# A change to a kernel

A Trainium2 kernel in Tile for eight cores. Each change is traced through the code before it is run; then its result is given, and at the end why.

## The inputs

From the reference program:

~~~python
kernel_name = 'mk_adaln_d1_jaxref_r8_333ef6'
~~~

The reference program's inputs, by name, type and shape, before any split over the cores:

~~~text
L0_attn_x: bfloat16 [16, 256, 128]
L0_attn_A_log: bfloat16 [64]
L0_attn_WB: bfloat16 [64, 128]
L0_attn_bB: bfloat16 [64]
L0_attn_WC: bfloat16 [64, 128]
L0_attn_bC: bfloat16 [64]
L0_attn_Wd: bfloat16 [1, 128]
L0_attn_bd: bfloat16 [1]
L0_attn_Wo: bfloat16 [128, 64]
L0_attn_bo: bfloat16 [128]
L0_ffn_centroids: bfloat16 [64, 128]
L0_ffn_expert_biases: bfloat16 [64]
L0_ffn_Ws_up: bfloat16 [128, 64]
L0_ffn_Ws_down: bfloat16 [64, 128]
L0_ffn_W_up: bfloat16 [64, 128, 64]
L0_ffn_W_down: bfloat16 [64, 64, 128]
L0_c: bfloat16 [16, 128]
L0_wmod: bfloat16 [128, 768]
~~~

## The kernel

This version passes the check below.

~~~python
import concourse.bass as bass
import concourse.tile as tile
from concourse import mybir
from concourse.masks import make_identity
F32 = mybir.dt.float32
BF16 = mybir.dt.bfloat16
ACT = mybir.ActivationFunctionType
ALU = mybir.AluOpType
AX = mybir.AxisListType
EPS_LN = 1e-5
EPS = 1e-6
def input_shard_spec():
    ax = ("core_a", "core_b", "hbm")
    return {"L0_attn_x": (ax, None, None), "L0_c": (ax, None)}
def kernel(tc, ins, outs):
    nc = tc.nc
    V, S, G, T = nc.vector, nc.scalar, nc.gpsimd, nc.tensor
    x = ins["L0_attn_x"]
    out = outs[0]
    ET = mybir.EngineType
    with (
        tc.tile_pool(name="w", bufs=1) as wp,
        tc.tile_pool(name="a", bufs=1) as ap,
        tc.tile_pool(name="dram", bufs=1, space=bass.MemoryType.DRAM) as dp,
        tc.tile_pool(name="pu", bufs=2, space=bass.MemoryType.PSUM) as pu,
        tc.tile_pool(name="px", bufs=1, space=bass.MemoryType.PSUM) as px,
        tc.tile_pool(name="pm", bufs=2, space=bass.MemoryType.PSUM) as pm,
        nc.allow_non_contiguous_dma("small weights"),
        tc.manual_schedule(engines={ET.PE, ET.Activation, ET.DVE, ET.Pool, ET.SP}),
    ):
        def sb(shape, dt, name):
            return wp.tile(shape, dt, name=name)
        def col(name):
            return ins[name].rearrange("(n o) -> n o", o=1)
        x_sb = sb([128, 2, 2, 128], BF16, "x_sb")
        xv = x.rearrange("b (c p j) d -> b p c (j d)", c=2, j=2)
        cT = sb([128, 2], BF16, "cT")
        wmod = sb([128, 768], BF16, "wmod")
        wstk = sb([128, 128], BF16, "wstk")
        wo = sb([128, 64], BF16, "wo")
        cols = sb([128, 5], BF16, "cols")
        eb1 = sb([1, 64], BF16, "eb1")
        wsu = sb([128, 64], BF16, "wsu")
        wsd = sb([64, 128], BF16, "wsd")
        wup = sb([128, 64, 64], BF16, "wup")
        wdn = sb([128, 32, 128], BF16, "wdn")
        wdn_src = ins["L0_ffn_W_down"].rearrange("(q a) f d -> (a f) q d", a=2)
        wup_src = ins["L0_ffn_W_up"].rearrange("e d f -> d e f")
        for b in range(2):
            nc.sync.dma_start(out=x_sb[b * 64:(b + 1) * 64, :, :, :].rearrange("p c j d -> p c (j d)"), in_=xv[b])
        nc.scalar.dma_start(out=cT[:], in_=ins["L0_c"].rearrange("b d -> d b"))
        nc.scalar.dma_start(out=wmod[:], in_=ins["L0_wmod"][:, :])
        nc.sync.dma_start(out=cols[:, 3:4], in_=ins["L0_attn_Wd"].rearrange("o n -> n o"))
        nc.sync.dma_start(out=wstk[0:64, :], in_=ins["L0_attn_WB"][:, :])
        nc.sync.dma_start(out=wstk[64:128, :], in_=ins["L0_ffn_centroids"][:, :])
        nc.sync.dma_start(out=cols[:, 4:5], in_=ins["L0_attn_bd"].rearrange("(o n) -> o n", o=1).to_broadcast([128, 1]))
        for a in range(2):
            nc.sync.dma_start(out=cols[a * 64:(a + 1) * 64, 0:1], in_=col("L0_attn_A_log"))
        for a in range(2):
            nc.sync.dma_start(out=cols[a * 64:(a + 1) * 64, 1:2], in_=col("L0_attn_bB"))
        nc.sync.dma_start(out=cols[:, 2:3], in_=col("L0_attn_bo"))
        nc.sync.dma_start(out=wo[:], in_=ins["L0_attn_Wo"][:, :])
        nc.sync.dma_start(out=eb1[:], in_=ins["L0_ffn_expert_biases"].rearrange("(o n) -> o n", o=1))
        nc.sync.dma_start(out=wsu[:], in_=ins["L0_ffn_Ws_up"][:, :])
        nc.sync.dma_start(out=wsd[:], in_=ins["L0_ffn_Ws_down"][:, :])
        for i in range(4):
            nc.sync.dma_start(out=wup[:, i * 16:(i + 1) * 16, :], in_=wup_src[:, i * 16:(i + 1) * 16, :])
        for i in range(2):
            nc.sync.dma_start(out=wdn[:, i * 16:(i + 1) * 16, :], in_=wdn_src[:, i * 16:(i + 1) * 16, :])
        S.preload_act_table_set("silu_and_others")
        idf = sb([128, 128], F32, "idf")
        make_identity(nc, idf[:])
        mhalf = sb([128, 2], F32, "mhalf")
        V.memset(mhalf[:], -0.5)
        ones1 = sb([1, 128], BF16, "ones1")
        V.memset(ones1[:], 1.0)
        cum = ap.tile([128, 257], F32, name="cum")
        V.memset(cum[:, 0:1], 0.0)
        idb = sb([128, 128], BF16, "idb")
        V.tensor_copy(out=idb[:], in_=idf[:])
        st1 = sb([128, 2, 2, 6], F32, "st1")
        mv1 = sb([128, 2, 2, 2], F32, "mv1")
        r1 = sb([128, 2, 2], F32, "r1")
        def stats(src, st, mv, r, c):
            for j in range(2):
                V.bn_stats(out=st[:, c, j, :], in_=src(j))
            for j in range(2):
                V.bn_aggr(out=mv[:, c, j, :], in_=st[:, c, j, :])
            V.tensor_scalar(out=r[:, c, :], in0=mv[:, c, :, 1], scalar1=EPS_LN, scalar2=None, op0=ALU.add)
            G.tensor_tensor(out=r[:, c, :], in0=r[:, c, :], in1=mhalf[:], op=ALU.pow)
        sc = sb([128, 2], F32, "sc")
        S.activation(sc[:], cT[:], ACT.Silu)
        S.preload_act_table_set("softplus")
        stats(lambda j: x_sb[:, 0, j, :], st1, mv1, r1, 0)
        hl = sb([128, 4], BF16, "hl")
        V.tensor_copy(out=hl[:, 0:2], in_=sc[:])
        V.tensor_sub(out=hl[:, 2:4], in0=sc[:], in1=hl[:, 0:2])
        stats(lambda j: x_sb[:, 1, j, :], st1, mv1, r1, 1)
        mb = pu.tile([128, 4, 256], F32, name="mb", tag="up")
        mod_ps = mb[:, 2, 0:24].rearrange("p (i k) -> p i k", i=6)
        for i in (1, 0, 2, 3, 4, 5):
            T.matmul(mod_ps[:, i, :], lhsT=wmod[:, i * 128:(i + 1) * 128], rhs=hl[:], start=True, stop=True)
        mod = sb([128, 6, 2], F32, "mod")
        mtmp = sb([128, 6, 4], F32, "mtmp")
        V.tensor_copy(out=mtmp[:], in_=mod_ps)
        V.tensor_add(out=mod[:], in0=mtmp[:, :, 0:2], in1=mtmp[:, :, 2:4])
        ca1 = sb([128, 2], F32, "ca1")
        V.tensor_scalar(out=ca1[:], in0=mod[:, 1, :], scalar1=1.0, scalar2=None, op0=ALU.add)
        colf = sb([128, 5], F32, "colf")
        V.tensor_copy(out=colf[:], in_=cols[:])
        wt_ps = pm.tile([128, 128], BF16, name="wt_ps", tag="m")
        T.transpose(wt_ps[:], wstk[:], idb[:])
        wbT = sb([128, 64], F32, "wbT")
        cen2 = sb([128, 2, 64], F32, "cen2")
        wdr = sb([128, 64], F32, "wdr")
        V.tensor_copy(out=wdr[:], in_=colf[:, 3:4].to_broadcast([128, 64]))
        S.copy(out=wbT[:], in_=wt_ps[:, 0:64])
        h1 = sb([128, 2, 2, 128], F32, "h1")
        h1T_ps = mb[:, 0:2, :].rearrange("p c (j b t) -> p c j b t", j=2, b=2)
        h1T = sb([128, 2, 2, 64, 2], F32, "h1T")
        for c in range(2):
            for j in range(2):
                V.tensor_scalar(out=h1[:, c, j, :], in0=x_sb[:, c, j, :], scalar1=mv1[:, c, j, 0:1], scalar2=r1[:, c, j:j + 1],
                                op0=ALU.subtract, op1=ALU.mult)
        db = pu.tile([128, 4, 256], F32, name="db", tag="up")
        dl_ps = db[:, 0, :]
        bt_ps = db[:, 2, :]
        for c in range(2):
            for j in range(2):
                T.transpose(mb[:, c, j * 128:(j + 1) * 128], h1[:, c, j, :], idf[:])
            V.tensor_scalar(out=h1T[:, 0, c].rearrange("p t j -> p j t"), in0=h1T_ps[:, c, :, 0, :],
                            scalar1=ca1[:, 0:1], scalar2=mod[:, 0, 0:1], op0=ALU.mult, op1=ALU.add)
            S.activation(h1T[:, 1, c].rearrange("p t j -> p j t"), h1T_ps[:, c, :, 1, :], ACT.Identity,
                         bias=mod[:, 0, 1:2], scale=ca1[:, 1:2])
            if c == 0:
                Ap = sb([128, 1], F32, "Ap")
                S.activation(Ap[:], colf[:, 0:1], ACT.Softplus)
            for b in range(2):
                T.matmul(dl_ps[b * 64:(b + 1) * 64, c * 128:(c + 1) * 128], lhsT=wdr[:],
                         rhs=h1T[:, b, c].rearrange("p t j -> p (t j)"), start=True, stop=True)
            for b in range(2):
                T.matmul(bt_ps[b * 64:(b + 1) * 64, c * 128:(c + 1) * 128], lhsT=wbT[:],
                         rhs=h1T[:, b, c].rearrange("p t j -> p (t j)"), start=True, stop=True)
        A = sb([128, 1], F32, "A")
        V.tensor_scalar(out=A[:], in0=Ap[:], scalar1=-1.0, scalar2=None, op0=ALU.mult)
        Ah = sb([128, 1], F32, "Ah")
        V.tensor_scalar(out=Ah[:], in0=Ap[:], scalar1=-0.5, scalar2=None, op0=ALU.mult)
        cb1 = sb([128, 2], F32, "cb1")
        G.tensor_scalar(out=cb1[:], in0=mod[:, 4, :], scalar1=1.0, scalar2=None, op0=ALU.add)
        gm = mod[:].rearrange("p (h i) b -> p h i b", h=2)[:, :, 2, :]
        gs = sb([128, 2, 2], F32, "gs")
        G.tensor_scalar(out=gs[:], in0=gm, scalar1=0.0, scalar2=2.0, op0=ALU.is_ge, op1=ALU.mult)
        G.tensor_scalar(out=gs[:], in0=gs[:], scalar1=-1.0, scalar2=None, op0=ALU.add)
        gx = sb([128, 2, 2], F32, "gx")
        G.tensor_tensor(out=gx[:], in0=gs[:], in1=gm, op=ALU.mult)
        G.tensor_scalar(out=gx[:], in0=gx[:], scalar1=0.25, scalar2=None, op0=ALU.max)
        gt = sb([128, 2, 2], F32, "gt")
        G.tensor_tensor(out=gt[:], in0=gs[:], in1=gx[:], op=ALU.mult)
        wos = sb([128, 2, 64], F32, "wos")
        for b in range(2):
            G.tensor_scalar(out=wos[:, b, :], in0=wo[:], scalar1=gt[:, 0, b:b + 1], scalar2=None, op0=ALU.mult)
        gabo = sb([128, 2], F32, "gabo")
        G.tensor_scalar(out=gabo[:], in0=gt[:, 0, :], scalar1=colf[:, 2:3], scalar2=None, op0=ALU.mult)
        bcol = sb([128, 2, 2, 64], F32, "bcol")
        G.tensor_copy(out=bcol[:, 0], in_=gabo[:].unsqueeze(2).to_broadcast([128, 2, 64]))
        G.tensor_copy(out=bcol[:, 1], in_=gt[:, 1, :].unsqueeze(2).to_broadcast([128, 2, 64]))
        woT_ps = mb[:, 3, 0:128]
        T.transpose(woT_ps, wos[:].rearrange("p b n -> p (b n)"), idf[:])
        gb_ps = mb[:, 3, 128:256]
        T.matmul(gb_ps, lhsT=bcol[:, 1].rearrange("p b t -> p (b t)"), rhs=idf[:], start=True, stop=True)
        x2_ps = [px.tile([128, 2, 128], F32, name=f"x2_ps{c}", tag=f"y{c}") for c in range(2)]
        for c in range(2):
            T.matmul(x2_ps[c][:], lhsT=idb[:], rhs=x_sb[:, c], start=True, stop=False, skip_group_check=True)
            T.matmul(x2_ps[c][:], lhsT=bcol[:, 0].rearrange("p b t -> p (b t)"), rhs=idf[:].unsqueeze(1).to_broadcast([128, 2, 128]),
                     start=False, stop=False, skip_group_check=True)
        def a_t(nm):
            return ap.tile([128, 256], F32, name=nm)
        dlt, th, E_, Ct, C2, t1, rd, z, ss = (a_t(n) for n in ("dlt", "th", "E_", "Ct", "C2", "t1", "rd", "z", "ss"))
        t2 = a_t("t2")
        Q = ap.tile([128, 2, 64, 2], F32, name="Q")
        cs = [slice(c * 128, (c + 1) * 128) for c in range(2)]
        for c in range(2):
            S.activation(dlt[:, cs[c]], dl_ps[:, cs[c]], ACT.Softplus, bias=colf[:, 4:5])
        S.preload_act_table_set("exp_and_others")
        for c in range(2):
            V.tensor_tensor_scan(out=cum[:, 1 + c * 128:129 + c * 128], data0=dlt[:, cs[c]], data1=dlt[:, cs[c]],
                                 initial=cum[:, c * 128:c * 128 + 1], op0=ALU.add, op1=ALU.bypass)
        iA = sb([128, 1], F32, "iA")
        V.tensor_scalar(out=iA[:], in0=A[:], scalar1=EPS, scalar2=None, op0=ALU.add)
        V.reciprocal(out=iA[:], in_=iA[:])
        woT = sb([128, 128], F32, "woT")
        V.tensor_copy(out=woT[:], in_=woT_ps)
        for c in range(2):
            S.activation(Ct[:, cs[c]], cum[:, cs[c]], ACT.Exp, scale=A[:])
            S.activation(th[:, cs[c]], dlt[:, cs[c]], ACT.Tanh, scale=Ah[:])
            S.activation(E_[:, cs[c]], dlt[:, cs[c]], ACT.Exp, scale=A[:])
            S.activation(C2[:, cs[c]], Ct[:, cs[c]], ACT.Square)
        S.preload_act_table_set("sigmoid_and_others")
        gbB = sb([128, 128], F32, "gbB")
        S.copy(out=gbB[:], in_=gb_ps)
        for i in range(2):
            S.copy(out=cen2[:, i, :], in_=wt_ps[:, 64:128])
        def scan_a(c):
            V.tensor_scalar(out=rd[:, cs[c]], in0=Ct[:, cs[c]], scalar1=EPS, scalar2=None, op0=ALU.add)
            V.reciprocal(out=rd[:, cs[c]], in_=rd[:, cs[c]])
            V.scalar_tensor_tensor(out=t1[:, cs[c]], in0=E_[:, cs[c]], scalar=1.0, in1=th[:, cs[c]], op0=ALU.add, op1=ALU.mult)
            V.tensor_scalar(out=t1[:, cs[c]], in0=t1[:, cs[c]], scalar1=1.0, scalar2=-1.0, op0=ALU.add, op1=ALU.add)
            V.scalar_tensor_tensor(out=t2[:, cs[c]], in0=bt_ps[:, cs[c]], scalar=colf[:, 1:2], in1=t1[:, cs[c]], op0=ALU.add, op1=ALU.mult)
        def scan_b(c):
            V.tensor_mul(out=z[:, cs[c]], in0=t2[:, cs[c]], in1=rd[:, cs[c]])
            V.tensor_tensor_scan(out=ss[:, cs[c]], data0=z[:, cs[c]], data1=z[:, cs[c]],
                                 initial=0.0 if c == 0 else ss[:, 127:128], op0=ALU.add, op1=ALU.bypass)
            V.scalar_tensor_tensor(out=Q[:, c].rearrange("p t j -> p (t j)"), in0=ss[:, cs[c]], scalar=iA[:], in1=C2[:, cs[c]],
                                   op0=ALU.mult, op1=ALU.mult)
            for j in range(2):
                for b in range(2):
                    T.matmul(x2_ps[c][b * 64:(b + 1) * 64, j, :], lhsT=Q[b * 64:(b + 1) * 64, c, :, j], rhs=woT[b * 64:(b + 1) * 64, :],
                             start=False, stop=(j == 1), skip_group_check=True)
        st2 = sb([128, 2, 2, 6], F32, "st2")
        mv2 = sb([128, 2, 2, 2], F32, "mv2")
        r2 = sb([128, 2, 2], F32, "r2")
        x2 = sb([128, 2, 2, 128], F32, "x2")
        h2 = sb([128, 2, 2, 128], F32, "h2")
        h2T = sb([128, 2, 2, 2, 64], F32, "h2T")
        h2Tb = sb([128, 2, 2, 2, 64], BF16, "h2Tb")
        def ln2_a(c):
            stats(lambda j: x2_ps[c][:, j, :], st2, mv2, r2, c)
            S.copy(out=x2[:, c], in_=x2_ps[c][:])
        def ln2_b(c):
            for j in range(2):
                V.tensor_scalar(out=h2[:, c, j, :], in0=x2_ps[c][:, j, :], scalar1=mv2[:, c, j, 0:1], scalar2=r2[:, c, j:j + 1],
                                op0=ALU.subtract, op1=ALU.mult)
            h2T_ps = pm.tile([128, 2, 2, 64], F32, name="h2T_ps", tag="m")
            for j in range(2):
                T.transpose(h2T_ps[:, j].rearrange("p b t -> p (b t)"), h2[:, c, j, :], idf[:])
            for b in range(2):
                V.tensor_scalar(out=h2T[:, c, :, b, :], in0=h2T_ps[:, :, b, :],
                                scalar1=cb1[:, b:b + 1], scalar2=mod[:, 3, b:b + 1], op0=ALU.mult, op1=ALU.add)
                S.activation(h2Tb[:, c, :, b, :], h2T_ps[:, :, b, :], ACT.Identity, bias=mod[:, 3, b:b + 1], scale=cb1[:, b:b + 1])
        sg = sb([128, 2, 2, 64], F32, "sg")
        m8 = sb([128, 2, 2, 8], F32, "m8")
        br = sb([128, 2, 2, 64], F32, "br")
        w_ = sb([128, 2, 2, 64], F32, "w_")
        ws = sb([128, 2, 2], F32, "ws")
        cw = sb([128, 2, 2, 64], BF16, "cw")
        cwT = sb([64, 2, 256], BF16, "cwT")
        cwd = [dp.tile([64, 256], BF16, name=f"cwd{c}") for c in range(2)]
        cwb = sb([128, 2, 32, 256], BF16, "cwb")
        def aff(c):
            af_ps = pm.tile([128, 2, 2, 64], F32, name="af_ps", tag="m")
            for j in range(2):
                T.matmul(af_ps[:, j], lhsT=h2T[:, c, j].rearrange("p b t -> p (b t)"), rhs=cen2[:], start=(j == 0), stop=False,
                         skip_group_check=True)
            T.matmul(af_ps[:, :, 1, :], lhsT=ones1[:], rhs=eb1[:].unsqueeze(1).to_broadcast([1, 2, 64]), start=False, stop=True,
                     skip_group_check=True)
            S.activation(sg[:, c], af_ps[:, :, 0, :], ACT.Sigmoid)
            return af_ps
        def route(c, af_ps):
            for j in range(2):
                V.max(out=m8[:, c, j, :], in_=af_ps[:, j, 1, :])
                V.match_replace(out=br[:, c, j, :], in_to_replace=m8[:, c, j, :], in_values=af_ps[:, j, 1, :], imm_value=-3.0e38)
            V.scalar_tensor_tensor(out=w_[:, c], in0=br[:, c], scalar=-2.0e38, in1=sg[:, c], op0=ALU.is_le, op1=ALU.mult)
            V.tensor_reduce(out=ws[:, c], in_=w_[:, c], axis=AX.X, op=ALU.add)
            V.tensor_scalar(out=ws[:, c], in0=ws[:, c], scalar1=1e-8, scalar2=None, op0=ALU.add)
            V.reciprocal(out=ws[:, c], in_=ws[:, c])
            for j in range(2):
                V.tensor_scalar(out=cw[:, c, j, :], in0=w_[:, c, j, :], scalar1=ws[:, c, j:j + 1], scalar2=None, op0=ALU.mult)
            cwT_ps = pm.tile([64, 2, 128], BF16, name="cwT_ps", tag="m")
            for j in range(2):
                T.transpose(cwT_ps[:, j, :], cw[:, c, j, :], idb[:])
            V.tensor_copy(out=cwT[:, c], in_=cwT_ps[:].rearrange("e j t -> e (j t)"))
            nc.sync.dma_start(out=cwd[c][:], in_=cwT[:, c])
            for q0 in range(0, 32, 8):
                for a in range(2):
                    src = cwd[c][:].rearrange("(o q a) t -> o q a t", a=2, o=1)[:, q0:q0 + 8, a, :]
                    nc.sync.dma_start(out=cwb[a * 64:(a + 1) * 64, c, q0:q0 + 8, :], in_=src.to_broadcast([64, 8, 256]))
        scan_a(0)
        scan_b(0)
        scan_a(1)
        ln2_a(0)
        scan_b(1)
        ln2_b(0)
        ln2_a(1)
        af0 = aff(0)
        route(0, af0)
        ln2_b(1)
        af1 = aff(1)
        S.preload_act_table_set("silu_and_others")
        mine = sb([128, 2, 2, 128], BF16, "mine")
        every = sb([128, 2, 8, 256], BF16, "every")
        sl = sb([128, 2, 33, 256], BF16, "sl")
        wup2 = wup[:].rearrange("p (q a) f -> p q (a f)", a=2)
        rhs = [h2Tb[:, c].rearrange("p j b t -> p (j b t)") for c in range(2)]
        y_ps = [px.tile([128, 2, 128], F32, name=f"y_ps{c}", tag=f"y{c}") for c in range(2)]
        def up(i):
            c, q0 = i // 8, (i % 8) * 4
            u = pu.tile([128, 4, 256], F32, name="u", tag="up")
            for q in range(4):
                T.matmul(u[:, q, :], lhsT=wup2[:, q0 + q, :], rhs=rhs[c], start=True, stop=True)
            S.activation(sl[:, c, q0:q0 + 4, :], u[:], ACT.Silu)
        def mul(i):
            c, q0 = i // 8, (i % 8) * 4
            V.tensor_mul(out=sl[:, c, q0:q0 + 4, :], in0=sl[:, c, q0:q0 + 4, :], in1=cwb[:, c, q0:q0 + 4, :])
        def down(i):
            c, q0 = i // 8, (i % 8) * 4
            for q in range(q0, q0 + 4):
                for j in range(2):
                    T.matmul(y_ps[c][:, j, :], lhsT=sl[:, c, q, j * 128:(j + 1) * 128], rhs=wdn[:, q, :], start=False,
                             stop=(q == 31 and j == 1), skip_group_check=True)
        def shared(c):
            ups = pm.tile([64, 256], F32, name="ups", tag="m")
            T.matmul(ups[:], lhsT=wsu[:], rhs=rhs[c], start=True, stop=True)
            S.activation(sl[0:64, c, 32, :], ups[:], ACT.Silu)
            for j in range(2):
                T.matmul(y_ps[c][:, j, :], lhsT=sl[0:64, c, 32, j * 128:(j + 1) * 128], rhs=wsd[:], start=(j == 0), stop=False,
                         skip_group_check=True)
        def finish(c):
            yg = ap.tile([128, 2, 128], F32, name="yg")
            V.tensor_tensor(out=yg[:], in0=y_ps[c][:], in1=gbB[:].unsqueeze(1).to_broadcast([128, 2, 128]), op=ALU.mult)
            V.tensor_add(out=mine[:, c], in0=yg[:], in1=x2[:, c])
        for i in range(2):
            up(i)
        route(1, af1)
        for i in range(2, 8):
            up(i)
        dn = 0
        shared(0)
        for i in range(8, 16):
            up(i)
            for _ in range(2):
                if dn <= i - 3:
                    mul(dn)
                    down(dn)
                    dn += 1
                    if dn == 8:
                        finish(0)
            if i == 9:
                shared(1)
        while dn < 16:
            mul(dn)
            down(dn)
            dn += 1
        finish(1)
        ov = out.rearrange("(r b) (c p j) d -> b c p r (j d)", b=2, c=2, j=2)
        for c in range(2):
            with tc.collective(replica_groups=[list(range(8))], shared_outs=[every[:, c]], sems=1) as cc:
                (recv,) = cc.sems
                cc.remote_dma_broadcast_einops(every[:, c], mine[:, c].rearrange("p j d -> p (j d)"), remote_sem=recv,
                                               repeat="R p f -> S p R f")
                cc.wait_inc(recv, 16, acquire=[every[:, c]])
            for b, eng in ((0, nc.sync), (1, nc.scalar)):
                eng.dma_start(out=ov[b, c], in_=every[b * 64:(b + 1) * 64, c])
~~~

## The check

Each version is built for the chip and then run in the instruction-level simulator with its race detector on. The run must end, and the outputs must be finite and agree with the reference within bounds. A version can fail by a data race, a semaphore race, a deadlock, NaN or inf, wrong values, a read of memory that it has not written, or a refusal by the build. The simulator fills memory that was never written with NaN and refuses most reads of bytes that still belong to an earlier tile. Tile gives a tile its slot at its first write; tiles of one tag take their slots in the order in which the code first writes them, while other ready work may be reordered; a deadlock over slots is found when the kernel is built.

## Change 1, to the kernel above

~~~diff
--- before.py
+++ after.py
@@ -38,7 +38,6 @@
         wmod = sb([128, 768], BF16, "wmod")
         wstk = sb([128, 128], BF16, "wstk")
         wo = sb([128, 64], BF16, "wo")
-        cols = sb([128, 5], BF16, "cols")
         eb1 = sb([1, 64], BF16, "eb1")
         wsu = sb([128, 64], BF16, "wsu")
         wsd = sb([64, 128], BF16, "wsd")
@@ -46,20 +45,23 @@
         wdn = sb([128, 32, 128], BF16, "wdn")
         wdn_src = ins["L0_ffn_W_down"].rearrange("(q a) f d -> (a f) q d", a=2)
         wup_src = ins["L0_ffn_W_up"].rearrange("e d f -> d e f")
+        cWd, cbd, cA, cbB, cbo = (sb([128, 1], BF16, n) for n in ("cWd", "cbd", "cA", "cbB", "cbo"))
+        def twice(t):
+            return t.rearrange("(b p) ... -> b p ...", b=2)
         for b in range(2):
-            nc.sync.dma_start(out=x_sb[b * 64:(b + 1) * 64, :, :, :].rearrange("p c j d -> p c (j d)"), in_=xv[b])
+            (nc.sync if b == 0 else nc.gpsimd).dma_start(out=x_sb[b * 64:(b + 1) * 64].rearrange("p c j d -> p c (j d)"), in_=xv[b])
         nc.scalar.dma_start(out=cT[:], in_=ins["L0_c"].rearrange("b d -> d b"))
         nc.scalar.dma_start(out=wmod[:], in_=ins["L0_wmod"][:, :])
-        nc.sync.dma_start(out=cols[:, 3:4], in_=ins["L0_attn_Wd"].rearrange("o n -> n o"))
         nc.sync.dma_start(out=wstk[0:64, :], in_=ins["L0_attn_WB"][:, :])
         nc.sync.dma_start(out=wstk[64:128, :], in_=ins["L0_ffn_centroids"][:, :])
-        nc.sync.dma_start(out=cols[:, 4:5], in_=ins["L0_attn_bd"].rearrange("(o n) -> o n", o=1).to_broadcast([128, 1]))
+        nc.sync.dma_start(out=cWd[:], in_=ins["L0_attn_Wd"].rearrange("o n -> n o"))
+        nc.sync.dma_start(out=cbd[:], in_=ins["L0_attn_bd"].rearrange("(o n) -> o n", o=1).to_broadcast([128, 1]))
         for a in range(2):
-            nc.sync.dma_start(out=cols[a * 64:(a + 1) * 64, 0:1], in_=col("L0_attn_A_log"))
+            nc.sync.dma_start(out=cA[a * 64:(a + 1) * 64, :], in_=col("L0_attn_A_log"))
+        nc.sync.dma_start(out=wo[:], in_=ins["L0_attn_Wo"][:, :])
         for a in range(2):
-            nc.sync.dma_start(out=cols[a * 64:(a + 1) * 64, 1:2], in_=col("L0_attn_bB"))
-        nc.sync.dma_start(out=cols[:, 2:3], in_=col("L0_attn_bo"))
-        nc.sync.dma_start(out=wo[:], in_=ins["L0_attn_Wo"][:, :])
+            nc.sync.dma_start(out=cbB[a * 64:(a + 1) * 64, :], in_=col("L0_attn_bB"))
+        nc.sync.dma_start(out=cbo[:], in_=col("L0_attn_bo"))
         nc.sync.dma_start(out=eb1[:], in_=ins["L0_ffn_expert_biases"].rearrange("(o n) -> o n", o=1))
         nc.sync.dma_start(out=wsu[:], in_=ins["L0_ffn_Ws_up"][:, :])
         nc.sync.dma_start(out=wsd[:], in_=ins["L0_ffn_Ws_down"][:, :])
@@ -70,6 +72,8 @@
         S.preload_act_table_set("silu_and_others")
         idf = sb([128, 128], F32, "idf")
         make_identity(nc, idf[:])
+        lneps = sb([128, 1], F32, "lneps")
+        V.memset(lneps[:], -13.815510557964274)
         mhalf = sb([128, 2], F32, "mhalf")
         V.memset(mhalf[:], -0.5)
         ones1 = sb([1, 128], BF16, "ones1")
@@ -91,60 +95,75 @@
         sc = sb([128, 2], F32, "sc")
         S.activation(sc[:], cT[:], ACT.Silu)
         S.preload_act_table_set("softplus")
+        h1 = [[sb([128, 128], F32, f"h1{c}{j}") for j in range(2)] for c in range(2)]
+        h1T = [[sb([128, 64, 2], F32, f"h1T{c}{b}") for b in range(2)] for c in range(2)]
+        hl = sb([128, 4], BF16, "hl")
+        mod = sb([128, 6, 2], F32, "mod")
+        mtmp = sb([128, 6, 4], F32, "mtmp")
+        ca1 = sb([128, 2], F32, "ca1")
+        mb = pu.tile([128, 2, 512], F32, name="mb", tag="up")
+        h1T_ps = [[mb[:, b, 0:128].rearrange("p (j t) -> p j t", j=2) for b in range(2)], None]
+        wt_ps = px.tile([128, 128], BF16, name="wt_ps", tag="y0")
+        mod_ps = px.tile([128, 6, 4], F32, name="mod_ps", tag="y1")
+        wbT = sb([128, 64], F32, "wbT")
+        cen2 = sb([128, 2, 64], F32, "cen2")
+        wdr = sb([128, 64], F32, "wdr")
+        def norm1(c):
+            for j in range(2):
+                V.tensor_scalar(out=h1[c][j][:], in0=x_sb[:, c, j, :], scalar1=mv1[:, c, j, 0:1], scalar2=r1[:, c, j:j + 1],
+                                op0=ALU.subtract, op1=ALU.mult)
+        def tr1(c):
+            if c == 1:
+                t = [pm.tile([128, 2, 64], F32, name=f"h1p{b}", tag="m") for b in range(2)]
+                h1T_ps[1] = [t[0][:], t[1][:]]
+            for b in range(2):
+                for j in range(2):
+                    T.transpose(h1T_ps[c][b][:, j], h1[c][j][b * 64:(b + 1) * 64, :], idf[b * 64:(b + 1) * 64, b * 64:(b + 1) * 64])
+        def evac1(c):
+            V.tensor_scalar(out=h1T[c][0][:].rearrange("p t j -> p j t"), in0=h1T_ps[c][0],
+                            scalar1=ca1[:, 0:1], scalar2=mod[:, 0, 0:1], op0=ALU.mult, op1=ALU.add)
+            S.activation(h1T[c][1][:].rearrange("p t j -> p j t"), h1T_ps[c][1], ACT.Identity,
+                         bias=mod[:, 0, 1:2], scale=ca1[:, 1:2])
         stats(lambda j: x_sb[:, 0, j, :], st1, mv1, r1, 0)
-        hl = sb([128, 4], BF16, "hl")
         V.tensor_copy(out=hl[:, 0:2], in_=sc[:])
         V.tensor_sub(out=hl[:, 2:4], in0=sc[:], in1=hl[:, 0:2])
         stats(lambda j: x_sb[:, 1, j, :], st1, mv1, r1, 1)
-        mb = pu.tile([128, 4, 256], F32, name="mb", tag="up")
-        mod_ps = mb[:, 2, 0:24].rearrange("p (i k) -> p i k", i=6)
-        for i in (1, 0, 2, 3, 4, 5):
+        for i in range(6):
             T.matmul(mod_ps[:, i, :], lhsT=wmod[:, i * 128:(i + 1) * 128], rhs=hl[:], start=True, stop=True)
-        mod = sb([128, 6, 2], F32, "mod")
-        mtmp = sb([128, 6, 4], F32, "mtmp")
-        V.tensor_copy(out=mtmp[:], in_=mod_ps)
+        T.transpose(wt_ps[:], wstk[:], idb[:])
+        S.copy(out=wbT[:], in_=wt_ps[:, 0:64])
+        norm1(0)
+        V.tensor_copy(out=mtmp[:], in_=mod_ps[:])
         V.tensor_add(out=mod[:], in0=mtmp[:, :, 0:2], in1=mtmp[:, :, 2:4])
-        ca1 = sb([128, 2], F32, "ca1")
         V.tensor_scalar(out=ca1[:], in0=mod[:, 1, :], scalar1=1.0, scalar2=None, op0=ALU.add)
-        colf = sb([128, 5], F32, "colf")
-        V.tensor_copy(out=colf[:], in_=cols[:])
-        wt_ps = pm.tile([128, 128], BF16, name="wt_ps", tag="m")
-        T.transpose(wt_ps[:], wstk[:], idb[:])
-        wbT = sb([128, 64], F32, "wbT")
-        cen2 = sb([128, 2, 64], F32, "cen2")
-        wdr = sb([128, 64], F32, "wdr")
-        V.tensor_copy(out=wdr[:], in_=colf[:, 3:4].to_broadcast([128, 64]))
-        S.copy(out=wbT[:], in_=wt_ps[:, 0:64])
-        h1 = sb([128, 2, 2, 128], F32, "h1")
-        h1T_ps = mb[:, 0:2, :].rearrange("p c (j b t) -> p c j b t", j=2, b=2)
-        h1T = sb([128, 2, 2, 64, 2], F32, "h1T")
-        for c in range(2):
-            for j in range(2):
-                V.tensor_scalar(out=h1[:, c, j, :], in0=x_sb[:, c, j, :], scalar1=mv1[:, c, j, 0:1], scalar2=r1[:, c, j:j + 1],
-                                op0=ALU.subtract, op1=ALU.mult)
-        db = pu.tile([128, 4, 256], F32, name="db", tag="up")
-        dl_ps = db[:, 0, :]
-        bt_ps = db[:, 2, :]
-        for c in range(2):
-            for j in range(2):
-                T.transpose(mb[:, c, j * 128:(j + 1) * 128], h1[:, c, j, :], idf[:])
-            V.tensor_scalar(out=h1T[:, 0, c].rearrange("p t j -> p j t"), in0=h1T_ps[:, c, :, 0, :],
-                            scalar1=ca1[:, 0:1], scalar2=mod[:, 0, 0:1], op0=ALU.mult, op1=ALU.add)
-            S.activation(h1T[:, 1, c].rearrange("p t j -> p j t"), h1T_ps[:, c, :, 1, :], ACT.Identity,
-                         bias=mod[:, 0, 1:2], scale=ca1[:, 1:2])
-            if c == 0:
-                Ap = sb([128, 1], F32, "Ap")
-                S.activation(Ap[:], colf[:, 0:1], ACT.Softplus)
+        G.tensor_copy(out=wdr[:], in_=cWd[:].to_broadcast([128, 64]))
+        tr1(0)
+        evac1(0)
+        norm1(1)
+        tr1(1)
+        colf = sb([128, 3], F32, "colf")
+        for i, t in enumerate((cbd, cbB, cbo)):
+            G.tensor_copy(out=colf[:, i:i + 1], in_=t[:])
+        db = pu.tile([128, 2, 512], F32, name="db", tag="up")
+        dl_ps, bt_ps = db[:, 0, 0:256], db[:, 1, 0:256]
+        dlt = ap.tile([128, 256], F32, name="dlt")
+        cs = [slice(c * 128, (c + 1) * 128) for c in range(2)]
+        def proj(dst, w, c):
             for b in range(2):
-                T.matmul(dl_ps[b * 64:(b + 1) * 64, c * 128:(c + 1) * 128], lhsT=wdr[:],
-                         rhs=h1T[:, b, c].rearrange("p t j -> p (t j)"), start=True, stop=True)
-            for b in range(2):
-                T.matmul(bt_ps[b * 64:(b + 1) * 64, c * 128:(c + 1) * 128], lhsT=wbT[:],
-                         rhs=h1T[:, b, c].rearrange("p t j -> p (t j)"), start=True, stop=True)
+                T.matmul(dst[b * 64:(b + 1) * 64, cs[c]], lhsT=w[:], rhs=h1T[c][b][:].rearrange("p t j -> p (t j)"),
+                         start=True, stop=True)
+        proj(dl_ps, wdr, 0)
+        S.activation(dlt[:, cs[0]], dl_ps[:, cs[0]], ACT.Softplus, bias=colf[:, 0:1])
+        evac1(1)
+        proj(dl_ps, wdr, 1)
+        S.activation(dlt[:, cs[1]], dl_ps[:, cs[1]], ACT.Softplus, bias=colf[:, 0:1])
+        proj(bt_ps, wbT, 0)
+        proj(bt_ps, wbT, 1)
+        Ap = sb([128, 1], F32, "Ap")
+        S.activation(Ap[:], cA[:], ACT.Softplus)
+        S.preload_act_table_set("exp_and_others")
         A = sb([128, 1], F32, "A")
-        V.tensor_scalar(out=A[:], in0=Ap[:], scalar1=-1.0, scalar2=None, op0=ALU.mult)
         Ah = sb([128, 1], F32, "Ah")
-        V.tensor_scalar(out=Ah[:], in0=Ap[:], scalar1=-0.5, scalar2=None, op0=ALU.mult)
         cb1 = sb([128, 2], F32, "cb1")
         G.tensor_scalar(out=cb1[:], in0=mod[:, 4, :], scalar1=1.0, scalar2=None, op0=ALU.add)
         gm = mod[:].rearrange("p (h i) b -> p h i b", h=2)[:, :, 2, :]
@@ -164,79 +183,97 @@
         bcol = sb([128, 2, 2, 64], F32, "bcol")
         G.tensor_copy(out=bcol[:, 0], in_=gabo[:].unsqueeze(2).to_broadcast([128, 2, 64]))
         G.tensor_copy(out=bcol[:, 1], in_=gt[:, 1, :].unsqueeze(2).to_broadcast([128, 2, 64]))
-        woT_ps = mb[:, 3, 0:128]
-        T.transpose(woT_ps, wos[:].rearrange("p b n -> p (b n)"), idf[:])
-        gb_ps = mb[:, 3, 128:256]
-        T.matmul(gb_ps, lhsT=bcol[:, 1].rearrange("p b t -> p (b t)"), rhs=idf[:], start=True, stop=True)
+        woT_ps = pm.tile([128, 128], F32, name="woT_ps", tag="m")
+        T.transpose(woT_ps[:], wos[:].rearrange("p b n -> p (b n)"), idf[:])
+        gb_ps = pm.tile([128, 128], F32, name="gb_ps", tag="m")
+        T.matmul(gb_ps[:], lhsT=bcol[:, 1].rearrange("p b t -> p (b t)"), rhs=idf[:], start=True, stop=True)
+        def a_t(nm):
+            return [ap.tile([128, 128], F32, name=f"{nm}{c}") for c in range(2)]
+        th, E_, Ct, C2, t1, t2, rd, z, ss = (a_t(n) for n in ("th", "E_", "Ct", "C2", "t1", "t2", "rd", "z", "ss"))
+        Q = [ap.tile([128, 64, 2], F32, name=f"Q{c}") for c in range(2)]
+        V.tensor_tensor_scan(out=cum[:, 1:129], data0=dlt[:, cs[0]], data1=dlt[:, cs[0]],
+                             initial=0.0, op0=ALU.add, op1=ALU.bypass)
+        V.tensor_scalar(out=A[:], in0=Ap[:], scalar1=-1.0, scalar2=None, op0=ALU.mult)
+        V.tensor_scalar(out=Ah[:], in0=Ap[:], scalar1=-0.5, scalar2=None, op0=ALU.mult)
+        V.tensor_tensor_scan(out=cum[:, 129:257], data0=dlt[:, cs[1]], data1=dlt[:, cs[1]],
+                             initial=cum[:, 128:129], op0=ALU.add, op1=ALU.bypass)
+        iA = sb([128, 1], F32, "iA")
+        V.tensor_scalar(out=iA[:], in0=A[:], scalar1=EPS, scalar2=None, op0=ALU.add)
+        V.reciprocal(out=iA[:], in_=iA[:])
+        woT = sb([128, 128], F32, "woT")
         x2_ps = [px.tile([128, 2, 128], F32, name=f"x2_ps{c}", tag=f"y{c}") for c in range(2)]
+        for c in range(2):
+            S.activation(Ct[c][:], cum[:, cs[c]], ACT.Exp, scale=A[:])
+            S.activation(th[c][:], dlt[:, cs[c]], ACT.Tanh, scale=Ah[:])
+            S.activation(E_[c][:], dlt[:, cs[c]], ACT.Exp, scale=A[:])
+            S.activation(C2[c][:], Ct[c][:], ACT.Square)
+        S.preload_act_table_set("sigmoid_and_others")
+        S.activation(rd[1][:], cum[:, cs[1]], ACT.Sigmoid, scale=Ap[:], bias=lneps[:])
+        gbB = sb([128, 128], F32, "gbB")
+        for i in range(2):
+            S.copy(out=cen2[:, i, :], in_=wt_ps[:, 64:128])
+        S.copy(out=gbB[:], in_=gb_ps[:])
+        def q_mm(c):
+            for j in range(2):
+                for b in range(2):
+                    T.matmul(x2_ps[c][b * 64:(b + 1) * 64, j, :], lhsT=Q[c][b * 64:(b + 1) * 64, :, j], rhs=woT[b * 64:(b + 1) * 64, :],
+                             start=False, stop=(j == 1), skip_group_check=True)
+        def w_a(c):
+            V.scalar_tensor_tensor(out=t1[c][:], in0=E_[c][:], scalar=1.0, in1=th[c][:], op0=ALU.add, op1=ALU.mult)
+        def w_b(c):
+            V.tensor_scalar(out=t1[c][:], in0=t1[c][:], scalar1=1.0, scalar2=-1.0, op0=ALU.add, op1=ALU.add)
+        def w_c(c):
+            V.scalar_tensor_tensor(out=t2[c][:], in0=bt_ps[:, cs[c]], scalar=colf[:, 1:2], in1=t1[c][:], op0=ALU.add, op1=ALU.mult)
+        def s_b(c):
+            V.tensor_tensor_scan(out=ss[c][:], data0=z[c][:], data1=z[c][:],
+                                 initial=0.0 if c == 0 else ss[0][:, 127:128], op0=ALU.add, op1=ALU.bypass)
+        def s_c(c):
+            V.scalar_tensor_tensor(out=Q[c][:].rearrange("p t j -> p (t j)"), in0=ss[c][:], scalar=iA[:], in1=C2[c][:],
+                                   op0=ALU.mult, op1=ALU.mult)
+        V.tensor_scalar(out=rd[0][:], in0=Ct[0][:], scalar1=EPS, scalar2=None, op0=ALU.add)
+        V.reciprocal(out=rd[0][:], in_=rd[0][:])
+        V.tensor_copy(out=woT[:], in_=woT_ps[:])
+        w_a(0)
+        w_a(1)
+        w_b(0)
+        w_b(1)
+        w_c(0)
+        w_c(1)
+        V.tensor_mul(out=z[0][:], in0=t2[0][:], in1=rd[0][:])
+        s_b(0)
+        s_c(0)
         for c in range(2):
             T.matmul(x2_ps[c][:], lhsT=idb[:], rhs=x_sb[:, c], start=True, stop=False, skip_group_check=True)
             T.matmul(x2_ps[c][:], lhsT=bcol[:, 0].rearrange("p b t -> p (b t)"), rhs=idf[:].unsqueeze(1).to_broadcast([128, 2, 128]),
                      start=False, stop=False, skip_group_check=True)
-        def a_t(nm):
-            return ap.tile([128, 256], F32, name=nm)
-        dlt, th, E_, Ct, C2, t1, rd, z, ss = (a_t(n) for n in ("dlt", "th", "E_", "Ct", "C2", "t1", "rd", "z", "ss"))
-        t2 = a_t("t2")
-        Q = ap.tile([128, 2, 64, 2], F32, name="Q")
-        cs = [slice(c * 128, (c + 1) * 128) for c in range(2)]
-        for c in range(2):
-            S.activation(dlt[:, cs[c]], dl_ps[:, cs[c]], ACT.Softplus, bias=colf[:, 4:5])
-        S.preload_act_table_set("exp_and_others")
-        for c in range(2):
-            V.tensor_tensor_scan(out=cum[:, 1 + c * 128:129 + c * 128], data0=dlt[:, cs[c]], data1=dlt[:, cs[c]],
-                                 initial=cum[:, c * 128:c * 128 + 1], op0=ALU.add, op1=ALU.bypass)
-        iA = sb([128, 1], F32, "iA")
-        V.tensor_scalar(out=iA[:], in0=A[:], scalar1=EPS, scalar2=None, op0=ALU.add)
-        V.reciprocal(out=iA[:], in_=iA[:])
-        woT = sb([128, 128], F32, "woT")
-        V.tensor_copy(out=woT[:], in_=woT_ps)
-        for c in range(2):
-            S.activation(Ct[:, cs[c]], cum[:, cs[c]], ACT.Exp, scale=A[:])
-            S.activation(th[:, cs[c]], dlt[:, cs[c]], ACT.Tanh, scale=Ah[:])
-            S.activation(E_[:, cs[c]], dlt[:, cs[c]], ACT.Exp, scale=A[:])
-            S.activation(C2[:, cs[c]], Ct[:, cs[c]], ACT.Square)
-        S.preload_act_table_set("sigmoid_and_others")
-        gbB = sb([128, 128], F32, "gbB")
-        S.copy(out=gbB[:], in_=gb_ps)
-        for i in range(2):
-            S.copy(out=cen2[:, i, :], in_=wt_ps[:, 64:128])
-        def scan_a(c):
-            V.tensor_scalar(out=rd[:, cs[c]], in0=Ct[:, cs[c]], scalar1=EPS, scalar2=None, op0=ALU.add)
-            V.reciprocal(out=rd[:, cs[c]], in_=rd[:, cs[c]])
-            V.scalar_tensor_tensor(out=t1[:, cs[c]], in0=E_[:, cs[c]], scalar=1.0, in1=th[:, cs[c]], op0=ALU.add, op1=ALU.mult)
-            V.tensor_scalar(out=t1[:, cs[c]], in0=t1[:, cs[c]], scalar1=1.0, scalar2=-1.0, op0=ALU.add, op1=ALU.add)
-            V.scalar_tensor_tensor(out=t2[:, cs[c]], in0=bt_ps[:, cs[c]], scalar=colf[:, 1:2], in1=t1[:, cs[c]], op0=ALU.add, op1=ALU.mult)
-        def scan_b(c):
-            V.tensor_mul(out=z[:, cs[c]], in0=t2[:, cs[c]], in1=rd[:, cs[c]])
-            V.tensor_tensor_scan(out=ss[:, cs[c]], data0=z[:, cs[c]], data1=z[:, cs[c]],
-                                 initial=0.0 if c == 0 else ss[:, 127:128], op0=ALU.add, op1=ALU.bypass)
-            V.scalar_tensor_tensor(out=Q[:, c].rearrange("p t j -> p (t j)"), in0=ss[:, cs[c]], scalar=iA[:], in1=C2[:, cs[c]],
-                                   op0=ALU.mult, op1=ALU.mult)
-            for j in range(2):
-                for b in range(2):
-                    T.matmul(x2_ps[c][b * 64:(b + 1) * 64, j, :], lhsT=Q[b * 64:(b + 1) * 64, c, :, j], rhs=woT[b * 64:(b + 1) * 64, :],
-                             start=False, stop=(j == 1), skip_group_check=True)
+        q_mm(0)
+        V.scalar_tensor_tensor(out=z[1][:], in0=rd[1][:], scalar=1.0 / EPS, in1=t2[1][:], op0=ALU.mult, op1=ALU.mult)
+        s_b(1)
+        s_c(1)
+        q_mm(1)
         st2 = sb([128, 2, 2, 6], F32, "st2")
         mv2 = sb([128, 2, 2, 2], F32, "mv2")
         r2 = sb([128, 2, 2], F32, "r2")
-        x2 = sb([128, 2, 2, 128], F32, "x2")
-        h2 = sb([128, 2, 2, 128], F32, "h2")
-        h2T = sb([128, 2, 2, 2, 64], F32, "h2T")
+        x2 = [sb([128, 2, 128], F32, f"x2{c}") for c in range(2)]
+        h2 = [[sb([128, 128], F32, f"h2{c}{j}") for j in range(2)] for c in range(2)]
+        h2T = [sb([128, 2, 2, 64], F32, f"h2T{c}") for c in range(2)]
         h2Tb = sb([128, 2, 2, 2, 64], BF16, "h2Tb")
         def ln2_a(c):
             stats(lambda j: x2_ps[c][:, j, :], st2, mv2, r2, c)
-            S.copy(out=x2[:, c], in_=x2_ps[c][:])
+            S.copy(out=x2[c][:], in_=x2_ps[c][:])
         def ln2_b(c):
             for j in range(2):
-                V.tensor_scalar(out=h2[:, c, j, :], in0=x2_ps[c][:, j, :], scalar1=mv2[:, c, j, 0:1], scalar2=r2[:, c, j:j + 1],
+                V.tensor_scalar(out=h2[c][j][:], in0=x2[c][:, j, :], scalar1=mv2[:, c, j, 0:1], scalar2=r2[:, c, j:j + 1],
                                 op0=ALU.subtract, op1=ALU.mult)
-            h2T_ps = pm.tile([128, 2, 2, 64], F32, name="h2T_ps", tag="m")
-            for j in range(2):
-                T.transpose(h2T_ps[:, j].rearrange("p b t -> p (b t)"), h2[:, c, j, :], idf[:])
+        def ln2_c(c):
+            h2T_ps = [pm.tile([128, 2, 64], F32, name=f"h2T_ps{b}", tag="m") for b in range(2)]
             for b in range(2):
-                V.tensor_scalar(out=h2T[:, c, :, b, :], in0=h2T_ps[:, :, b, :],
-                                scalar1=cb1[:, b:b + 1], scalar2=mod[:, 3, b:b + 1], op0=ALU.mult, op1=ALU.add)
-                S.activation(h2Tb[:, c, :, b, :], h2T_ps[:, :, b, :], ACT.Identity, bias=mod[:, 3, b:b + 1], scale=cb1[:, b:b + 1])
+                for j in range(2):
+                    T.transpose(h2T_ps[b][:, j, :], h2[c][j][b * 64:(b + 1) * 64, :], idf[b * 64:(b + 1) * 64, b * 64:(b + 1) * 64])
+            V.tensor_scalar(out=h2T[c][:, 0], in0=h2T_ps[0][:],
+                            scalar1=cb1[:, 0:1], scalar2=mod[:, 3, 0:1], op0=ALU.mult, op1=ALU.add)
+            S.activation(h2T[c][:, 1], h2T_ps[1][:], ACT.Identity, bias=mod[:, 3, 1:2], scale=cb1[:, 1:2])
+            S.copy(out=h2Tb[:, c].rearrange("p j b t -> p b j t"), in_=h2T[c][:])
         sg = sb([128, 2, 2, 64], F32, "sg")
         m8 = sb([128, 2, 2, 8], F32, "m8")
         br = sb([128, 2, 2, 64], F32, "br")
@@ -249,15 +286,16 @@
         def aff(c):
             af_ps = pm.tile([128, 2, 2, 64], F32, name="af_ps", tag="m")
             for j in range(2):
-                T.matmul(af_ps[:, j], lhsT=h2T[:, c, j].rearrange("p b t -> p (b t)"), rhs=cen2[:], start=(j == 0), stop=False,
+                T.matmul(af_ps[:, j], lhsT=h2T[c][:, :, j, :], rhs=cen2[:], start=(j == 0), stop=False,
                          skip_group_check=True)
             T.matmul(af_ps[:, :, 1, :], lhsT=ones1[:], rhs=eb1[:].unsqueeze(1).to_broadcast([1, 2, 64]), start=False, stop=True,
                      skip_group_check=True)
             S.activation(sg[:, c], af_ps[:, :, 0, :], ACT.Sigmoid)
             return af_ps
-        def route(c, af_ps):
+        def route_a(c, af_ps):
             for j in range(2):
                 V.max(out=m8[:, c, j, :], in_=af_ps[:, j, 1, :])
+            for j in range(2):
                 V.match_replace(out=br[:, c, j, :], in_to_replace=m8[:, c, j, :], in_values=af_ps[:, j, 1, :], imm_value=-3.0e38)
             V.scalar_tensor_tensor(out=w_[:, c], in0=br[:, c], scalar=-2.0e38, in1=sg[:, c], op0=ALU.is_le, op1=ALU.mult)
             V.tensor_reduce(out=ws[:, c], in_=w_[:, c], axis=AX.X, op=ALU.add)
@@ -265,25 +303,24 @@
             V.reciprocal(out=ws[:, c], in_=ws[:, c])
             for j in range(2):
                 V.tensor_scalar(out=cw[:, c, j, :], in0=w_[:, c, j, :], scalar1=ws[:, c, j:j + 1], scalar2=None, op0=ALU.mult)
+        def route_b(c):
             cwT_ps = pm.tile([64, 2, 128], BF16, name="cwT_ps", tag="m")
             for j in range(2):
                 T.transpose(cwT_ps[:, j, :], cw[:, c, j, :], idb[:])
             V.tensor_copy(out=cwT[:, c], in_=cwT_ps[:].rearrange("e j t -> e (j t)"))
-            nc.sync.dma_start(out=cwd[c][:], in_=cwT[:, c])
             for q0 in range(0, 32, 8):
                 for a in range(2):
-                    src = cwd[c][:].rearrange("(o q a) t -> o q a t", a=2, o=1)[:, q0:q0 + 8, a, :]
+                    src = cwT[:, c].rearrange("(q a) t -> a q t", a=2)[a, q0:q0 + 8].unsqueeze(0)
                     nc.sync.dma_start(out=cwb[a * 64:(a + 1) * 64, c, q0:q0 + 8, :], in_=src.to_broadcast([64, 8, 256]))
-        scan_a(0)
-        scan_b(0)
-        scan_a(1)
         ln2_a(0)
-        scan_b(1)
         ln2_b(0)
+        ln2_c(0)
         ln2_a(1)
         af0 = aff(0)
-        route(0, af0)
         ln2_b(1)
+        route_a(0, af0)
+        ln2_c(1)
+        route_b(0)
         af1 = aff(1)
         S.preload_act_table_set("silu_and_others")
         mine = sb([128, 2, 2, 128], BF16, "mine")
@@ -317,10 +354,11 @@
         def finish(c):
             yg = ap.tile([128, 2, 128], F32, name="yg")
             V.tensor_tensor(out=yg[:], in0=y_ps[c][:], in1=gbB[:].unsqueeze(1).to_broadcast([128, 2, 128]), op=ALU.mult)
-            V.tensor_add(out=mine[:, c], in0=yg[:], in1=x2[:, c])
+            V.tensor_add(out=mine[:, c], in0=yg[:], in1=x2[c][:])
         for i in range(2):
             up(i)
-        route(1, af1)
+        route_a(1, af1)
+        route_b(1)
         for i in range(2, 8):
             up(i)
         dn = 0
~~~

### Trace

1. Hunks in order.
- Hunks 1-2: `cols` splits into `cWd, cbd, cA, cbB, cbo`; half of `x_sb` loads from the gpsimd queue; `twice` is never called.
- Hunk 3: adds `lneps`.
- Hunk 4: splits `h1` and `h1T`. `mb` is [128,2,512]; `wt_ps` moves to tag y0 and `mod_ps` to y1. Transposes take 64 rows each; `colf` has 3 columns; `dlt` is made earlier.
- Hunk 5: `woT_ps` and `gb_ps` move to tag m; the scan tiles split per c; `rd[1]` comes from a sigmoid; the x2 seed matmuls move later; `ln2_b` reads `x2`, and `ln2_c` is new.
- Hunks 6-7: `route` splits into `route_a` and `route_b`; the DRAM write `cwd` goes, and the broadcast now reads `cwT` in SBUF.
- Hunk 8: `finish` reads `x2[c]`; `route_a(1, af1)` and `route_b(1)` follow `up(1)`.

2. Small columns. Does each consumer find its bytes? `enumerate((cbd, cbB, cbo))` gives bd at 0, bB at 1 and bo at 2. Softplus uses `colf[:, 0:1]`, `w_c` uses `colf[:, 1:2]`, and `gabo` uses `colf[:, 2:3]`. `wdr` comes from `cWd`, and `Ap` from both filled halves of `cA`. All of them match. The gpsimd load writes partitions 64-127 and the sync load 0-63, so `x_sb` is complete.

3. PSUM banks. `mb` and `db` are 2*512*4 = 4096 bytes, two banks each; two `up` slots take 4 banks, y0 and y1 take 2, and m takes 2: 8 in total.

4. Split transposes. For b=1, data and identity both start at partition 64: K=64, M=128, N=64, output [128,64]. `idf[64:128, 64:128]` is an identity. Can two row tiles write one bank together? The PSUM page of the Trainium skill calls that a collision. For c=0 the output is `mb[:, b, 0:128]`, one bank per b. For c=1 and in `ln2_c`, each b has its own m tile. `q_mm` puts both row tiles in one bank, but b=0 writes partitions 0-63 and b=1 writes 64-127, which are different quadrants. This closes.

5. Tags y0 and y1. `wt_ps` is last read by `S.copy(out=cen2[:, i, :], in_=wt_ps[:, 64:128])`; `x2_ps[0]` is first written later, by `lhsT=idb[:]`. Could that wait loop? The copy needs the exps and sigmoid, which need dlt, projections and `Ap`; every PE source of these precedes the x2 seed matmul. `mod_ps` is released by the `mtmp` copy. No cycle.

6. Tag m, two slots, in first-write order: h1p0, h1p1, woT, gb, h2T0/h2T1 (c=0), af0, h2T0/h2T1 (c=1), cwT0, af1, cwT1, ups.
- The woT slot needs `evac1(1)`, which `proj(dl_ps, wdr, 1)` already needs earlier on PE.
- af0 follows the Vector evacuation of h2T0.
- h2T1 (c=1) needs af0 free. Its last reader is in `route_a(0, af0)`, placed on Vector before `ln2_c(1)`.
- cwT0 needs h2T0 or h2T1 (c=1) evacuated; the first is again ahead on Vector.
- af1 needs h2T1, evacuated by ScalarE in `ln2_c(1)`.
- The shared tiles follow `route_a(1, af1)` and `route_b(1)`. No cycle.

7. Early interleave. ACT order is wbT, evac(0), dlt0, evac(1), dlt1, Ap. PE order is tr1(0), tr1(1), dl0, dl1, bt. dlt0 needs dl0, which needs evac(0); dl1 needs evac(1), which needs tr1(1), already issued. Vector runs norm1(1) before evac1(1). The chain advances.

8. The sigmoid. With C=exp(-Ap*cum), 1/(C+eps) = (1/eps)*sigmoid(Ap*cum + ln eps). `lneps` holds -13.8155, which is ln 1e-6; `scale=Ap[:]` and `1.0 / EPS` match. `cum[:, 128:256]` comes from the first scan (column 128) and the second (129 on). Column 0 is still memset, and the first scan's `initial=0.0` equals it. Sigmoid follows its own table preload. Finite and right.

9. `h2T[c]` is [p,b,j,t]. `h2T[c][:, :, j, :]` gives 2*64 = 128 stationary columns in (b,t) order, as the output rows require. It is a stepped pattern, (128,2),(1,64), within each partition. `h2Tb` is written through `p j b t -> p b j t`, so `rhs` keeps its order. `x2[c]` is written by `ln2_a` before `ln2_b` reads it.

10. The broadcast: `src = cwT[:, c].rearrange("(q a) t -> a q t", a=2)[a, q0:q0 + 8].unsqueeze(0)`, then `src.to_broadcast([64, 8, 256])`. `cwT` is [64,2,256] bf16 with experts on partitions, one row being 512 elements or 1024 bytes. The source therefore has dim 0 with step 0, count 64; dim 1 with step two rows, 1024 elements, count 8; dim 2 with step 1, count 256. Intended for a=0, q0=0: partitions 0,2,...,14. The last trip, a=1, q0=24, intends 49,51,...,63.
Does a DMA take partitions from dim 1? The DMA page of the Trainium skill states that an SBUF-side pattern whose non-leading dim steps whole partitions builds and runs, yet the partition comes from dim 0 alone and later steps run inside that partition's row. Its only exemption concerns a destination walked through a shape register; this is a source.

11. Following that reading. In trip a=0, q0=0, c=0, the k-th run starts at byte 2048*k of the row in partition 0. The tile's row ends at 1024, so k=0 is right while k=1..7 reach byte 14336+512, all outside `cwT`. A middle trip, q0=16, a=1, starts at partition 33 and leaves the row likewise. Those bytes belong to whatever lies after `cwT`, perhaps not yet written. The removed path read `cwd[c]` in DRAM, where a step of two rows is ordinary, and so avoided this. Were the pattern read flat, the values would be correct: expert 2q+a lands in half a of `cwb`, as `mul` expects. The hunk is sound only under that flat reading.

12. Remaining places. The dependency on the `cwT` copy is named through the same tile. The leftover `cwd` has no access. `mul` waits on `cwb`. `finish` and the broadcast collective change only in the `x2[c]` operand.

13. Weighing. Slots, banks, tables and algebra close. The one open fault is step 10, met on every schedule in the first `route_b(0)` if the partition rule is modelled: reads past the row of `cwT` into other or unwritten bytes. Wrong values or a refusal are secondary forms, and a flat address model would let it pass. The forecast is a read outside the tile, with considerable uncertainty.

Verdict before the run: it reads memory that it has not written, or goes out of bounds (chance of passing: 43 in 100).

### Result

The version was refused by the build.

~~~text
AssertionError: matmul: the stationary operand (lhsT) lowers to [[256, 128], [128, 2], [1, 64]], which must be a [K, M] pattern with exactly one free dimension (got 3 dims including the partition dim); slice or rearrange lhsT so its free dims merge (the compiler back end: "RHS AP can only have one free dimension")
~~~

## Trying a fix

The message prints the pattern of the stationary operand: partition step 256, count 128; then step 128, count 2; then step 1, count 64. In `aff`, `lhsT=h2T[c][:, :, j, :]` has exactly this shape. The change stores `h2T[c]` as [128, b, j, t], sizes 2, 2 and 64, so b steps 2*64 = 128 elements while t covers only 64. The two free dims cannot merge. Before, j stood ahead of b, and each j gave 128 adjacent elements. Step 9 saw the stepped pattern but accepted it. A repair can supply one free dim in (b, t) order. Storing j ahead of b does so at the three writes and reads in `ln2_c` and the one in `aff`, with no added copy. `Q[c][b * 64:(b + 1) * 64, :, j]` has one free dim, and no other `lhsT` has this slip.

~~~diff
--- before.py
+++ after.py
@@ -271,8 +271,8 @@
                 for j in range(2):
                     T.transpose(h2T_ps[b][:, j, :], h2[c][j][b * 64:(b + 1) * 64, :], idf[b * 64:(b + 1) * 64, b * 64:(b + 1) * 64])
-            V.tensor_scalar(out=h2T[c][:, 0], in0=h2T_ps[0][:],
+            V.tensor_scalar(out=h2T[c][:, :, 0, :], in0=h2T_ps[0][:],
                             scalar1=cb1[:, 0:1], scalar2=mod[:, 3, 0:1], op0=ALU.mult, op1=ALU.add)
-            S.activation(h2T[c][:, 1], h2T_ps[1][:], ACT.Identity, bias=mod[:, 3, 1:2], scale=cb1[:, 1:2])
-            S.copy(out=h2Tb[:, c].rearrange("p j b t -> p b j t"), in_=h2T[c][:])
+            S.activation(h2T[c][:, :, 1, :], h2T_ps[1][:], ACT.Identity, bias=mod[:, 3, 1:2], scale=cb1[:, 1:2])
+            S.copy(out=h2Tb[:, c], in_=h2T[c][:])
         sg = sb([128, 2, 2, 64], F32, "sg")
         m8 = sb([128, 2, 2, 8], F32, "m8")
@@ -287,5 +287,5 @@
             af_ps = pm.tile([128, 2, 2, 64], F32, name="af_ps", tag="m")
             for j in range(2):
-                T.matmul(af_ps[:, j], lhsT=h2T[c][:, :, j, :], rhs=cen2[:], start=(j == 0), stop=False,
+                T.matmul(af_ps[:, j], lhsT=h2T[c][:, j].rearrange("p b t -> p (b t)"), rhs=cen2[:], start=(j == 0), stop=False,
                          skip_group_check=True)
             T.matmul(af_ps[:, :, 1, :], lhsT=ones1[:], rhs=eb1[:].unsqueeze(1).to_broadcast([1, 2, 64]), start=False, stop=True,
~~~

For each j the stationary operand becomes step 1, count 128, so the refusal goes. The two evacuations write halves [128, 2, 64] at step 128, and `h2Tb` keeps its order, with no new tile or space. The risk is the fault of step 10, which the refusal hid: the source of `cwb` steps partitions in a later dim and may be refused or read outside `cwT`. That keeps the chance near even. Chance of passing: 52 in 100.

The patched version was refused by the build.

~~~text
AssertionError: AP partition dimension must have nonzero step
ant_traceback:   File "test.py", line 546, in test_kernel
_ret = kernel(tc, ins, outs)
File "kernel.py", line 323, in kernel
route_b(0)
File "kernel.py", line 314, in route_b
nc.sync.dma_start(out=cwb[a * 64:(a + 1) * 64, c, q0:q0 + 8, :], in_=src.to_broadcast([64, 8, 256]))
I-426:  SP DMACopy wait:S[DVE_88]>=74 wait:S[DMAHW6_88]>=32 out=[sym_ap(cwb_370)] in=[sym_ap(cwT_367)] queue=qSPDynamicHW mode=Copy oob_is_err=True cce_op=AluOpType.bypass single_packet=False ant_dge_precooked=False  update:S[DMAHW6_88]+=16 layer=timed_kernel
~~~

### A second try, on top of the first

The first try's cause held: `aff` lies after line 323, yet its refusal was raised ahead of this one, and `af0 = aff(0)` does precede `route_b(0)`. The first fault is gone and the hidden one of step 10 shows. At line 314 `unsqueeze(0)` puts a size-1 dim ahead of the expert dim of `cwT`, and `to_broadcast([64, 8, 256])` gives that leading dim count 64 and step 0. In SBUF dim 0 is the partition dim, so the build demands a nonzero step there; the 8 experts, two partitions apart, sit in a later dim. The change set this off by dropping the DRAM write. A repair can supply a source where both steps are plain addresses. Writing `cwT[:, c]` to the still declared `cwd[c]` and reading that back does; reordering the SBUF dims could not repeat over 64 destination partitions.

~~~diff
--- before.py
+++ after.py
@@ -309,7 +309,8 @@
                 T.transpose(cwT_ps[:, j, :], cw[:, c, j, :], idb[:])
             V.tensor_copy(out=cwT[:, c], in_=cwT_ps[:].rearrange("e j t -> e (j t)"))
+            nc.sync.dma_start(out=cwd[c][:], in_=cwT[:, c])
             for q0 in range(0, 32, 8):
                 for a in range(2):
-                    src = cwT[:, c].rearrange("(q a) t -> a q t", a=2)[a, q0:q0 + 8].unsqueeze(0)
+                    src = cwd[c][:].rearrange("(o q a) t -> o q a t", a=2, o=1)[:, q0:q0 + 8, a, :]
                     nc.sync.dma_start(out=cwb[a * 64:(a + 1) * 64, c, q0:q0 + 8, :], in_=src.to_broadcast([64, 8, 256]))
         ln2_a(0)
~~~

The two lines are those of the passing kernel, so the broadcast reads DRAM, where step 0 is allowed, and waits for the write to `cwd[c]`. Everything before `route_b(0)` has now been built once. Still open are the slot order of tag m with its two slots, the late reuse of y0 and y1, and the precision of the sigmoid form of `rd[1]`, which feeds the choice of experts. The steps on slots and algebra support a pass. Chance of passing: 82 in 100.

The patched version passed the check.

The patched version passed, so together the two tries close both refusals; it was not run on a chip. The first try was built alone and got past the first refusal; the second was not tested without the first. The patch cures the fault for the check, but it gives up the direct read of `cwT` in SBUF for the DRAM round trip. In the second try "`aff` lies after line 323" is false: its definition stands above that line, and `af0 = aff(0)` is called before `route_b(0)`. Line 314 is the `dma_start` with `to_broadcast`; `unsqueeze(0)` stands on the line before it.

## Why change 1 failed

Two rules of the build decide the case, each stated in its message: a stationary operand is a [K, M] pattern with exactly one free dimension, and the partition dimension of an SBUF access pattern needs a nonzero step. The passing kernel was protected by the merge of adjacent elements in `h2T[:, c, j].rearrange("p b t -> p (b t)")`, and by broadcasting from `cwd[c]` in DRAM, whose leading dimension names no partition.

On a chip. The build refuses this version, so no program exists and nothing reaches a chip.

The trace in hindsight. Step 9 went wrong. It wrote the refused pattern out, "(128,2),(1,64), within each partition", and closed it by the count of columns and their order. That a stationary operand may have two free dimensions was assumed. The printed code gave a strong sign: the earlier kernel merged the free dimensions with `rearrange("p b t -> p (b t)")` in this matmul, and change 1 dropped the merge. The exact rule is in the message.

Steps 10 and 11 suspected the right line for a second fault, and step 10 wrote "dim 0 with step 0, count 64". It then went on to the whole-partition step in dim 1, where the build objected to dim 0 itself. The predicted read outside the tile was never reached, as the refusal came first; the patched version has neither step in an SBUF source.

Step 11 calls the hunk sound under a flat reading; the build refuses it whatever the later dimensions mean. Step 13 called step 10 "the one open fault", and the verdict forecast a fault in the run, with a refusal only as a secondary form.

The steps on PSUM banks, slots and the sigmoid are consistent with the pass of the patched version.

To carry over. When a change reorders the dimensions of a tile that feeds `lhsT`, write out the step and count of each free dimension of the slice and check that they merge into one; a right column count and order are not enough. When a broadcast source moves from DRAM to SBUF, check that its dim 0 does not get step 0.
